# A change to a kernel

A Trainium2 kernel in raw Bass. Each change is traced through the code before it is run; then its result is given, and at the end why.

## The inputs

From the reference program:

~~~python
kernel_name = 'mk_conv_preact_d4_conv_nchw16_39d9e1'
~~~

The reference program's inputs, by name, type and shape:

~~~text
x: float32 [8, 16, 512, 512]
L0_conv_w_experts: float32 [3, 16, 16, 3, 3]
L0_conv_bias: float32 [16]
L0_conv_fc_w: float32 [3, 16]
L0_conv_fc_b: float32 [3]
L1_conv_weight: float32 [16, 16, 3, 3]
L2_conv_weight: float32 [16, 16, 3, 3]
L3_conv_filter_w: float32 [16, 16, 5]
~~~

## The kernel

This version passes the check below. Parts that the changes do not touch are left out, as marked.

~~~python
import concourse.bass as bass
from concourse import mybir
from contextlib import ExitStack
N_IMG, C, H, W = 8, 16, 512, 512
P = 128
ROWS = P // C
BLOCKS = 4
UNITS = H // (ROWS * BLOCKS)
Q = 32
LAYERS = 4
PAD = 2
WP = W + 2 * PAD
EARLY = 2
SLOTS = 4
HALF = BLOCKS // 2
TAPS = 3
EXPERTS = 3
SCRATCH = 4096
GROUP_EPS = 1e-5
SPLIT_SCALE = 64.0
SQUARE_COLS = 3 * TAPS * Q
DIAGONAL_TAPS = 5
WINDOW_COLS = 2 * TAPS * Q
DIAGONAL_COLS = WINDOW_COLS + 2 * DIAGONAL_TAPS * Q
WHOLE_FROM = 12
OUTER, INNER = (0, 3), (1, 2)
SQUARE_PIECES = [(0, -1, 1, 0), (0, 0, 3, C), (1, 5, 3, 0), (1, 8, 1, 3 * C)]
INNER_PIECES = [(0, 3), (1, 0)]
DIAGONAL_PIECES = [(0, 0, -1), (0, 1, 0), (0, 2, 1), (0, 3, 2), (1, 0, 1), (1, 1, 2), (1, 2, 3), (1, 3, 4)]
def build(nc, x, experts, bands, averages, small, out):
    fp32, fp16 = mybir.dt.float32, mybir.dt.float16
    ALU, ACT, AX = mybir.AluOpType, mybir.ActivationFunctionType, mybir.AxisListType
    EXTRA = [0, 1, 1, 0]
    STEPS = [2 * UNITS + n for n in EXTRA]
    W_COLS = [SQUARE_COLS, SQUARE_COLS, SQUARE_COLS, DIAGONAL_COLS]
    SMALL_STEPS = (5 + 2 * EARLY) * LAYERS + 6 + sum(EXTRA)
    DMA = 16
    ctx = ExitStack()
    with ctx:
        def sb(name, shape, dt):
            return ctx.enter_context(nc.sbuf_tensor(name, shape, dt))
        def sem(name):
            return ctx.enter_context(nc.semaphore(name))
        image = sb("image", [P, UNITS, BLOCKS, W], fp32)
        split = sb("split", [P, SLOTS, BLOCKS, 2, WP], fp16)
        windows = sb("windows", [P, 2, BLOCKS, 4, WP], fp16)
# ... lines 47 to 50 left out
        mixed_w = sb("mixed_w", [P, SQUARE_COLS], fp32)
        stats = sb("stats", [P, UNITS, BLOCKS, 6], fp32)
        group_avg = sb("group_avg_sb", [P, P], fp32)
        ones = sb("ones", [P, P], fp32)
# ... lines 55 to 67 left out
        top = sb("top", [P, 2], fp32)
        expd = sb("expd", [P, EXPERTS], fp32)
        total = sb("total", [P, 2], fp32)
        routing = sb("routing", [P, EXPERTS], fp32)
        psum = ctx.enter_context(nc.psum_tensor("psum", [P, 2, BLOCKS, W], fp32))
        fc_w, fc_b, bias = tiny[:, 0:EXPERTS], tiny[:, EXPERTS:2 * EXPERTS], tiny[:, 2 * EXPERTS:2 * EXPERTS + 1]
        mean_ps, var_ps, logit_ps = psum[:, 0, 0, 0:1], psum[:, 0, 1, 0:1], psum[:, 0, 2, 0:EXPERTS]
        waiting = [split[:, k, :, :, :].rearrange("p b s w -> p (b s w)")[:, 0:2 * BLOCKS * W].bitcast(fp32) for k in (2, 3)]
        stage = image[:, UNITS - 1, :, :].rearrange("p b w -> p (b w)")
        first_in = [sem(f"first_in{k}") for k in range(4)]
        x_in = [sem(f"x_in{k}") for k in range(4)]
        tail_in = [sem(f"unit{12 + k}_in") for k in range(4)]
        x_out = [sem(f"x_out{k}") for k in range(4)]
        moved = [sem("moved_14"), sem("moved_15")]
        windows_in = [sem(f"windows_in{k}") for k in range(4)]
        far_in = {k: sem(f"far_in{k}") for k in (0, 3)}
        row0_in = sem("row0_in")
        consts_in = sem("consts_in")
        bands_in = sem("bands_in")
        fixed_high = sem("fixed_high")
        fixed_low = sem("fixed_low")
        filled = sem("filled")
        high_done = sem("high_done")
        low_done = sem("low_done")
        split_done = sem("split_done")
        bias_done = sem("bias_done")
        conv_done = sem("conv_done")
        third_done = sem("third_done")
        y_third_done = sem("y_third_done")
        y_done = sem("y_done")
        stats_done = sem("stats_done")
# ... lines 99 to 110 left out
        mix_low = sem("mix_low")
        dve_step = sem("dve_step")
        block = ctx.enter_context(nc.Block())
        def halves(img, layer, i, k, h):
            return img * (2 * LAYERS * UNITS) + i * 8 + (2 * layer * UNITS + 2 * k + h)
        def step_in_layer(layer, i, k, h):
            first_unit = isinstance(i, int) and i == 0 and k == 0
            return 2 * k + h + (0 if first_unit else EXTRA[layer])
        def step(img, layer, i, k, h):
            return img * sum(STEPS) + i * 8 + (sum(STEPS[:layer]) + step_in_layer(layer, i, k, h) + 1)
        def edge_step(img, layer):
            return img * sum(STEPS) + (sum(STEPS[:layer]) + 3)
        def scalars_step(layer):
            return 5 * (layer + 1) + sum(2 * EARLY + EXTRA[l] + (6 if l == 0 else 0) for l in range(layer))
        def far_side(layer, u, k):
            return None if layer == 3 and u > 0 else {0: -1, 3: 1}.get(k)
        def far_dmas(layer, u, k):
            return 0 if far_side(layer, u, k) is None else 2 if layer < 3 else 1
        def near_dmas(layer, u, k):
            of_own_run = 8
            return of_own_run + (1 if layer == 3 and k in (0, 3) and far_side(layer, u, k) is None else 0)
        def windows_level(img, layer, i, k, dmas=near_dmas):
            def up_to(l, n):
                return dmas(l, k, k) + n * dmas(l, 4 + k, k)
            in_image = sum(up_to(l, 3) for l in range(LAYERS))
            before = sum(up_to(l, 3) for l in range(layer))
            return img * (DMA * in_image) + i * (DMA * dmas(layer, 4 + k, k)) + DMA * (before + up_to(layer, 0))
        def x_level(img, i):
            return img * (4 * BLOCKS * DMA) + (i * (BLOCKS * DMA) + BLOCKS * DMA)
        def x_in_level(img, i):
            return img * (3 * BLOCKS * DMA) + (i * (BLOCKS * DMA) + BLOCKS * DMA)
        def tail_level(img):
            return img * (BLOCKS * DMA) + BLOCKS * DMA
        def dram_rows(t, img, i, k, b):
            v = t[bass.ds(img, 1)].rearrange("o c (i k b r) w -> (o r) c i k b w", k=4, b=BLOCKS, r=ROWS)
            return v[:, :, bass.ds(i, 1), k, b, :]
        def image_block(i, k, b):
            return image[:, :, :, :].rearrange("p (i k) b w -> p i k b w", k=4)[:, bass.ds(i, 1), k, b, :]
        def image_half(i, k, h, n=HALF):
            v = image[:, :, :, :].rearrange("p u b w -> p (u b) w")
            return v[:, bass.ds(i * (4 * BLOCKS) + (k * BLOCKS + h * HALF), n), :]
        def runs(t, first, n, start, step_size, count, length):
            a = t[first:first + n]
            return bass.AP(a.tensor, a.offset + start, [[a.ap[0][0], n], [step_size, count], [1, length]])
        def sources(layer, u, k, side, first):
            at = lambda slot, b: (slot % SLOTS * BLOCKS + b) * (2 * WP)
            if side == 0:
                return [(0, BLOCKS, split, first, at(k, 0))]
            if side < 0:
                inside = (1, BLOCKS - 1, split, first, at(k, 0))
                if k > 0:
                    return [(0, BLOCKS, split, first, at(k, 0) - 2 * WP)]
                if u > 0:
                    return [(0, 1, split, first, at(SLOTS - 1, BLOCKS - 1)), inside]
                if layer == 0:
                    return [(0, 1, split, C, at(k, 0)), inside]
                return [(0, 1, wrap, 7 * C if layer < 3 else Q, 0), inside]
            inside = (0, BLOCKS - 1, split, first, at(k, 1))
            if k < 3:
                return [(0, BLOCKS, split, first, at(k, 1))]
            if u < UNITS - 1:
                return [inside, (BLOCKS - 1, 1, split, first, at(0, 0))]
            if layer == 0:
                return [inside, (BLOCKS - 1, 1, split, 6 * C, at(k, BLOCKS - 1))]
            return [inside, (BLOCKS - 1, 1, wrap, 0 if layer < 3 else Q, 0)]
        def fetch_windows(engine, done, layer, u, k, side, far=False):
            slot = k % 2 * BLOCKS * 4 * WP
            def share(first):
                return [run for run in sources(layer, u, k, side, first)
                        if far == (run[1] == 1 and side == far_side(layer, u, k))]
            if layer < 3:
                for window, row, n_rows, into in SQUARE_PIECES:
                    if row // ROWS == side:
                        for part in range(2):
                            for b, n, t, first, at in share(row % ROWS * C):
                                engine.dma_start(runs(windows, into + part * 4 * C, n_rows * C, slot + (b * 4 + window) * WP, 4 * WP, n, WP),
                                                 runs(t, first, n_rows * C, at + part * WP, 2 * WP, n, WP)).then_inc(done, DMA)
            else:
                for window, g, quadrant in DIAGONAL_PIECES:
                    if quadrant // 4 == side:
                        skew = 2 * (g - 1) - 3
                        c0 = max(0, -PAD - skew)
                        c1 = min(WP, W + PAD - skew)
                        length = c1 - c0 + (0 if (window, g) in INNER_PIECES and u < WHOLE_FROM else WP)
                        for b, n, t, first, at in share(quadrant % 4 * Q):
                            engine.dma_start(runs(windows, g * Q, Q, slot + (b * 4 + window * 2) * WP + c0, 4 * WP, n, length),
                                             runs(t, first, Q, at + c0 + skew + PAD, 2 * WP, n, length)).then_inc(done, DMA)
        @block.sync
        def _(sp):
            def store_unit(img, i, k):
                for b in range(BLOCKS):
                    sp.dma_start(dram_rows(out, img, i, k, b), image_block(i, k, b)).then_inc(x_out[k], DMA)
            def windows_step(img, layer, i, k, u):
# ... lines 204 to 209 left out
                sp.wait_ge(split_done, level)
                fetch_windows(sp, windows_in[k], layer, u, k, 0)
                fetch_windows(sp, windows_in[k], layer, u, k, -1)
                if u < UNITS - 1 and far_side(layer, u, k) != 1:
                    level = sp.to_reg(step(img, layer, i, k + 1, 0))
                    sp.wait_ge(bands_in, DMA)
                    sp.wait_ge(split_done, level)
                fetch_windows(sp, windows_in[k], layer, u, k, 1)
            def store_step(img, i, k):
                level = sp.to_reg(halves(img, 3, i, k, 2))
                sp.wait_ge(bands_in, DMA)
                sp.wait_ge(y_done, level)
                store_unit(img, i, k)
# ... lines 223 to 236 left out
            with sp.Fori(0, N_IMG) as img:
# ... lines 238 to 251 left out
                for u in range(4):
                    windows_step(img, 3, 0, u, u)
                    if u >= 2:
                        store_step(img, 0, u - 2)
                with sp.Fori(1, 3) as i:
                    for k in range(4):
                        windows_step(img, 3, i, k, 4 + k)
                        store_step(img, *((i, k - 2) if k >= 2 else (i - 1, k + 2)))
                for u in range(12, UNITS + 2):
                    if u < UNITS:
                        windows_step(img, 3, 3, u % 4, u)
                    store_step(img, *divmod(u - 2, 4))
                with sp.If(img < N_IMG - 1):
                    for n, k in enumerate((2, 3)):
                        level = sp.to_reg(x_level(img, 3))
# ... lines 267 to 270 left out
                        sp.wait_ge(tail_in[k], level)
                        sp.dma_start(image[:, UNITS - 2 + n, :, :].rearrange("p b w -> p (b w)"), waiting[n]).then_inc(moved[n], DMA)
            for k in range(4):
                sp.wait_ge(x_out[k], x_level(N_IMG - 1, 3))
        @block.gpsimd
        def _(pool):
            def pad_columns(layer, t):
                def col(w, n=1):
                    return t[..., PAD + w:PAD + w + n] if len(t.shape) == 3 else t[:, :, :, PAD + w:PAD + w + n]
                if layer == 3:
                    nc.gpsimd.memset(col(-2, 2), 0.0)
                    return nc.gpsimd.memset(col(W, 2), 0.0)
                left, right = (1, W - 2) if layer == 0 else (W - 1, 0)
                nc.gpsimd.tensor_copy(col(-1), col(left))
                return nc.gpsimd.tensor_copy(col(W), col(right))
            def pad_half(img, layer, i, k, h):
                level = pool.to_reg(step(img, layer, i, k, h))
                pool.wait_ge(filled, 1)
                pool.wait_ge(low_done, level)
                pad_columns(layer, split[:, k, HALF * h:HALF * h + HALF, :, :]).then_inc(split_done, 1)
            def far_step(img, layer, i, k, u):
                if u >= 2:
                    level = pool.to_reg(halves(img, layer, i, k - 1, 0))
                    pool.wait_ge(filled, 1)
                    pool.wait_ge(conv_done, level)
                if u == UNITS - 1 and EXTRA[layer]:
                    level = pool.to_reg(img * (2 * DMA) + layer * DMA)
                    pool.wait_ge(filled, 1)
                    pool.wait_ge(row0_in, level)
                if u == 0 and EXTRA[layer]:
                    level = pool.to_reg(edge_step(img, layer))
                elif k == 3 and u < UNITS - 1:
                    level = pool.to_reg(step(img, layer, i, k + 1, 0))
                else:
                    level = pool.to_reg(step(img, layer, i, k, 1))
                pool.wait_ge(filled, 1)
                pool.wait_ge(split_done, level)
                fetch_windows(pool, far_in[k], layer, u, k, far_side(layer, u, k), far=True)
            LOAD_LAG = 5
            def divmod_unit(i, k):
                return i + k // 4, k % 4
            def reload_step(img, i, k):
                with pool.If(img < N_IMG - 1):
                    level = pool.to_reg(x_level(img, i))
                    pool.wait_ge(filled, 1)
                    pool.wait_ge(x_out[k], level)
                    following = nc.s_assert_within(img + 1, 1, N_IMG - 1, skip_runtime_bounds_check_because="only images before the last come here")
                    for b in range(BLOCKS):
                        pool.dma_start(image_block(i, k, b), dram_rows(x, following, i, k, b)).then_inc(x_in[k], DMA)
            def inverse_root(n):
                pool.wait_ge(var_eps_done, n)
                nc.gpsimd.tensor_tensor(root[:, :], var_eps[:, :], minus_half[:, :], ALU.pow).then_inc(root_done, 1)
# ... lines 323 to 330 left out
            with pool.Fori(0, N_IMG) as img:
                for layer in range(LAYERS):
                    if layer > 0:
                        inverse_root(img * LAYERS + layer + 1)
                    for h in range(2):
                        pad_half(img, layer, 0, 0, h)
                    if EXTRA[layer]:
                        level = pool.to_reg(edge_step(img, layer))
                        pool.wait_ge(filled, 1)
                        pool.wait_ge(low_done, level)
                        pad_columns(layer, wrap[:, :, :]).then_inc(split_done, 1)
                    far_step(img, layer, 0, 0, 0)
                    for k in range(1, 4):
                        for h in range(2):
                            if layer == 0 and k >= 2:
                                level = pool.to_reg(step(img, layer, 0, k, h))
                                pool.wait_ge(filled, 1)
                                pool.wait_ge(high_done, level)
                                for col in (0, WP - 1):
                                    nc.gpsimd.memset(split[:, k, HALF * h:HALF * h + HALF, :, col:col + 1], 0.0)
                            pad_half(img, layer, 0, k, h)
                    def four_units(i, first):
                        for k in range(4):
                            for h in range(2):
                                pad_half(img, layer, i, k, h)
                                if layer < 3 and h == 0 and k == 0:
                                    far_step(img, layer, i - 1, 3, 7)
                                if layer < 3 and h == 0 and k == 1:
                                    far_step(img, layer, i, 0, 4)
                            if layer == 3 and not (first and k < LOAD_LAG - 4):
                                reload_step(img, *divmod_unit(i, k - LOAD_LAG))
                    four_units(1, True)
                    with pool.Fori(2, 4) as i:
                        four_units(i, False)
                    if layer < 3:
                        far_step(img, layer, 3, 3, UNITS - 1)
                    else:
                        reload_step(img, *divmod(11, 4))
                inverse_root(img * LAYERS + (LAYERS + 1))
        @block.scalar
        def _(act):
            def normalize(into, source, partitions=slice(0, P)):
                return nc.scalar.activation(into, source, ACT.Identity, bias=shift[partitions, :], scale=scale[partitions, :])
            def high_half(img, layer, i, k, h):
                source = image_half(i, k, h)
                if not (isinstance(i, int) and i == 0 and k < EARLY):
                    act.wait_ge(low_done, step(img, layer, i, k, h) - 2)
                    normalize(normed[:, step_in_layer(layer, i, k, h) % 2, :, :], source)
                normalize(split[:, k, HALF * h:HALF * h + HALF, 0, PAD:PAD + W], source).then_inc(high_done, 1)
            def high_unit(img, layer, i, k):
                act.wait_ge(conv_done, halves(img, layer, i - 1, k, 2))
                if k == 3 and layer < 3:
                    act.wait_ge(far_in[0], windows_level(img, layer, i, 0, far_dmas))
                else:
                    act.wait_ge(windows_in[(k + 1) % 4], windows_level(img, layer, i - 1 if k < 3 else i, (k + 1) % 4))
                for h in range(2):
                    high_half(img, layer, i, k, h)
                if layer == 0:
                    add_bias(img, i, k)
            def add_bias(img, i, k):
                level = act.to_reg(step(img, 0, i, k, 1))
                act.wait_ge(bands_in, DMA)
                act.wait_ge(high_done, level)
                if isinstance(i, int) and i == 0 and k < EARLY:
                    level = act.to_reg(step(img, 0, i, k, 1))
                    act.wait_ge(bands_in, DMA)
                    act.wait_ge(low_done, level)
                whole = image_half(i, k, 0, BLOCKS)
                nc.scalar.activation(whole, whole, ACT.Identity, bias=bias, scale=1.0).then_inc(bias_done, 1)
            def load_tail(img):
                following = nc.s_assert_within(img + 1, 1, N_IMG - 1, skip_runtime_bounds_check_because="only images before the last come here")
                for k in (0, 2, 3, 1):
                    if k < 2:
                        level = act.to_reg(x_level(img, 3))
                        act.wait_ge(bands_in, DMA)
                        act.wait_ge(x_out[k], level)
                    elif k == 2:
                        for side in (2, 3):
                            level = act.to_reg(windows_level(img, 3, 3, side))
                            act.wait_ge(bands_in, DMA)
                            act.wait_ge(windows_in[side], level)
                    for b in range(BLOCKS):
                        into = image_block(3, k, b) if k < 2 else waiting[k - 2][:, b * W:(b + 1) * W]
                        act.dma_start(into, dram_rows(x, following, 3, k, b)).then_inc(tail_in[k], DMA)
            act.wait_ge(bands_in, DMA)
            at = 0
            for layer in (1, 2, 3):
                nc.scalar.activation(weights[layer][:, 0, :], stage[:, at:at + W_COLS[layer]], ACT.Copy,
                                     scale=SPLIT_SCALE).then_inc(fixed_high, 1)
                at += W_COLS[layer]
            with act.Fori(0, N_IMG) as img:
                for layer in range(LAYERS):
                    act.wait_ge(dve_step, img * SMALL_STEPS + scalars_step(layer))
                    for k in range(4):
                        if layer == 0 and k >= 2:
                            with act.If(img > 0):
                                level = act.to_reg(img * DMA)
                                act.wait_ge(bands_in, DMA)
                                act.wait_ge(moved[k - 2], level)
                        high_half(img, layer, 0, k, 0)
                        if layer == 0 and k == 1:
                            act.wait_ge(top_done, img + 1)
                            nc.scalar.activation(expd[:, :], logits[:, :], ACT.Exp, bias=top[:, 1:2], scale=1.0,
                                                 accum_out=total[:, 0:1]).then_inc(exp_done, 1)
# ... lines 435 to 437 left out
                        if layer == 0 and k == EARLY - 1:
                            act.wait_ge(mixed_done, img + 1)
                            nc.scalar.copy(weights[0][:, 0, :], mixed_w[:, :]).then_inc(mix_high, 1)
                            for early in range(EARLY):
# ... lines 442 to 452 left out
        def _(dve):
            done = [0]
            def early_normalize(img, layer, k, h, edge=None):
                partitions = slice(0, P) if edge is None else edge
                if edge is not None:
                    dve.wait_ge(low_done, edge_step(img, layer) - 2)
                    into, source = normed[edge, 0, 0, :], image[edge, UNITS - 1, BLOCKS - 1, :]
                else:
                    if k > 0:
                        dve.wait_ge(low_done, step(img, layer, 0, k, h) - 2)
                    into, source = normed[:, step_in_layer(layer, 0, k, h) % 2, :, :], image_half(0, k, h)
                nc.vector.tensor_scalar(into, source, scale[partitions, :], shift[partitions, :],
                                        ALU.mult, ALU.add).then_inc(dve_step, 1)
                done[0] += 1
                return img * SMALL_STEPS + done[0]
            def low_half(img, layer, i, k, h):
                dve.wait_ge(high_done, step(img, layer, i, k, h))
                nc.vector.tensor_tensor(split[:, k, HALF * h:HALF * h + HALF, 1, PAD:PAD + W],
                                        normed[:, step_in_layer(layer, i, k, h) % 2, :, :],
                                        split[:, k, HALF * h:HALF * h + HALF, 0, PAD:PAD + W],
                                        ALU.subtract).then_inc(low_done, 1)
            def early_half(img, layer, k, h):
                dve.wait_ge(dve_step, early_normalize(img, layer, k, h))
                low_half(img, layer, 0, k, h)
            def first_unit(img, layer):
                normalized = [early_normalize(img, layer, 0, h) for h in range(2)]
                for h in range(2):
                    dve.wait_ge(dve_step, normalized[h])
                    low_half(img, layer, 0, 0, h)
            def low_unit(img, layer, i, k):
                low_half(img, layer, i, k, 0)
                low_half(img, layer, i, k, 1)
            def statistics(i, k, h):
                v = stats[:, :, :, :].rearrange("p u b s -> p (u b) s")
                for b in range(HALF):
                    block_no = i * (4 * BLOCKS) + (k * BLOCKS + h * HALF + b)
                    last = nc.vector.bn_stats(v[:, bass.ds(block_no, 1), :].rearrange("p o s -> p (o s)"),
                                              image[:, :, :, :].rearrange("p u b w -> p (u b) w")[:, bass.ds(block_no, 1), :].rearrange("p o w -> p (o w)"))
                last.then_inc(stats_done, 1)
            def output_half(img, layer, i, k, h, ahead=None):
                dve.wait_ge(conv_done, halves(img, layer, i, k, h + 1))
                if layer == 0:
                    dve.wait_ge(bias_done, img * UNITS + i * 4 + (k + 1))
                x_half = image_half(i, k, h)
                nc.vector.scalar_tensor_tensor(x_half, psum[:, k % 2, HALF * h:HALF * h + HALF, :], 1.0 / SPLIT_SCALE ** 2,
                                               x_half, ALU.mult, ALU.add).then_inc(y_done, 1)
                if ahead is not None:
                    low_half(img, layer, *ahead, h)
                if layer < 3:
                    dve.wait_ge(y_done, halves(img, layer, i, k, h + 1))
                    statistics(i, k, h)
            def output_unit(img, layer, i, k, ahead=None):
                output_half(img, layer, i, k, 0, ahead)
                output_half(img, layer, i, k, 1, ahead)
            def last_blocks(img, layer):
                for b in (2, 3):
# ... lines 509 to 512 left out
                    if layer == 0:
                        dve.wait_ge(bias_done, img * UNITS + UNITS)
                    x_block = image[:, UNITS - 1, b, :]
                    output = nc.vector.scalar_tensor_tensor(x_block, psum[:, 1, b, :], 1.0 / SPLIT_SCALE ** 2,
# ... lines 517 to 521 left out
                    else:
                        output.then_inc(y_done, 1)
                        dve.wait_ge(y_done, halves(img, layer, 3, 3, 2))
                        nc.vector.bn_stats(stats[:, UNITS - 1, b, :], x_block).then_inc(stats_done, 1)
            def next_statistics(img, *units):
                with dve.If(img < N_IMG - 1):
                    for i, k in units:
                        if isinstance(i, int) and i == 3:
                            dve.wait_ge(tail_in[k], tail_level(img))
                        else:
                            dve.wait_ge(x_in[k], x_in_level(img, i))
                        statistics(i, k, 0)
                        statistics(i, k, 1)
            def waiting_statistics(img):
                with dve.If(img < N_IMG - 1):
                    for n, k in enumerate((2, 3)):
                        dve.wait_ge(tail_in[k], tail_level(img))
                        for b in range(BLOCKS):
                            last = nc.vector.bn_stats(stats[:, UNITS - 2 + n, b, :], waiting[n][:, b * W:(b + 1) * W])
                            if b % HALF == HALF - 1:
                                last.then_inc(stats_done, 1)
            def last_statistics(img):
                with dve.If(img < N_IMG - 1):
                    dve.wait_ge(tail_in[1], tail_level(img))
                    statistics(3, 1, 0)
                    statistics(3, 1, 1)
                    level = dve.to_reg(halves(img, LAYERS, 4, 0, 0))
                    dve.wait_ge(consts_in, 3 * DMA)
                    dve.wait_ge(stats_done, level)
            def small(img, instruction):
                done[0] += 1
                instruction.then_inc(dve_step, 1)
                dve.wait_ge(dve_step, img * SMALL_STEPS + done[0])
            def partition_moments():
                nc.vector.bn_aggr(agg[:, :], stats[:, :, :, :].rearrange("p u b s -> p (u b s)")).then_inc(agg_done, 1)
            def partition_share(img, n):
                dve.wait_ge(mean_done, n)
                nc.vector.tensor_copy(mean[:, :], mean_ps)
                small(img, nc.vector.tensor_tensor(dev[:, :], agg[:, 0:1], mean_ps, ALU.subtract))
                nc.vector.scalar_tensor_tensor(var_p[:, :], dev[:, :], dev[:, :], agg[:, 1:2],
                                               ALU.mult, ALU.add).then_inc(var_p_done, 1)
            def add_eps(n):
                dve.wait_ge(var_done, n)
                nc.vector.tensor_scalar(var_eps[:, :], var_ps, GROUP_EPS, None, ALU.add).then_inc(var_eps_done, 1)
            def scalars(img, n):
                dve.wait_ge(root_done, n)
                small(img, nc.vector.scalar_tensor_tensor(newton[:, 0:1], root[:, :], var_eps[:, :], root[:, :],
                                                          ALU.mult, ALU.mult))
                small(img, nc.vector.tensor_scalar(newton[:, 1:2], newton[:, 0:1], -0.5, 1.5, ALU.mult, ALU.add))
                small(img, nc.vector.scalar_tensor_tensor(scale[:, :], root[:, :], SPLIT_SCALE, newton[:, 1:2],
                                                          ALU.mult, ALU.mult))
                small(img, nc.vector.scalar_tensor_tensor(shift[:, :], mean[:, :], -1.0, scale[:, :],
                                                          ALU.mult, ALU.mult))
            at = 0
            for layer in (1, 2, 3):
# ... lines 577 to 579 left out
                at += W_COLS[layer]
            for u in range(UNITS):
                i, k = divmod(u, 4)
                dve.wait_ge(first_in[k], x_level(0, i))
                statistics(i, k, 0)
                statistics(i, k, 1)
            dve.wait_ge(consts_in, 3 * DMA)
            dve.wait_ge(stats_done, 2 * UNITS)
            partition_moments()
            partition_share(0, 1)
            add_eps(1)
            scalars(0, 1)
            with dve.Fori(0, N_IMG) as img:
                for layer in range(LAYERS):
                    if layer > 0:
                        level = dve.to_reg(halves(img, layer, 4, 0, 0))
                        dve.wait_ge(consts_in, 3 * DMA)
                        dve.wait_ge(stats_done, level)
                        n = img * LAYERS + (layer + 1)
                        partition_moments()
                        partition_share(img, n)
                        add_eps(n)
                        scalars(img, n)
                    if layer == 0:
                        nc.vector.tensor_scalar(zed[:, :], fc_w, dev[:, :], scale[:, :], ALU.mult, ALU.mult).then_inc(zed_done, 1)
                        first_unit(img, layer)
                        dve.wait_ge(logit_done, img + 1)
                        small(img, nc.vector.scalar_tensor_tensor(logits[:, :], logit_ps, 1.0 / (SPLIT_SCALE * ROWS), fc_b,
                                                             ALU.mult, ALU.add))
                        small(img, nc.vector.reduce_max(top[:, 0:1], logits[:, :], AX.X))
                        nc.vector.tensor_scalar(top[:, 1:2], top[:, 0:1], -1.0, None, ALU.mult).then_inc(top_done, 1)
                        early_half(img, layer, 1, 0)
                        dve.wait_ge(exp_done, img + 1)
                        small(img, nc.vector.reciprocal(total[:, 1:2], total[:, 0:1]))
                        small(img, nc.vector.tensor_scalar(routing[:, :], expd[:, :], total[:, 1:2], SPLIT_SCALE, ALU.mult, ALU.mult))
                        small(img, nc.vector.tensor_scalar(mixed_w[:, :], expert_w[:, 0, :], routing[:, 0:1], None, ALU.mult))
                        small(img, nc.vector.scalar_tensor_tensor(mixed_w[:, :], expert_w[:, 1, :], routing[:, 1:2], mixed_w[:, :],
                                                             ALU.mult, ALU.add))
                        nc.vector.scalar_tensor_tensor(mixed_w[:, :], expert_w[:, 2, :], routing[:, 2:3], mixed_w[:, :],
                                                       ALU.mult, ALU.add).then_inc(mixed_done, 1)
                        dve.wait_ge(mix_high, img + 1)
                        nc.vector.tensor_tensor(weights[0][:, 1, :], mixed_w[:, :], weights[0][:, 0, :],
                                                ALU.subtract).then_inc(mix_low, 1)
                        early_half(img, layer, 1, 1)
                    else:
                        first_unit(img, layer)
                        if EXTRA[layer]:
                            edge = slice(3 * Q, 4 * Q)
                            dve.wait_ge(dve_step, early_normalize(img, layer, 0, 0, edge))
                            dve.wait_ge(high_done, edge_step(img, layer))
                            nc.vector.tensor_tensor(wrap[edge, 1, PAD:PAD + W], normed[edge, 0, 0, :],
                                                    wrap[edge, 0, PAD:PAD + W], ALU.subtract).then_inc(low_done, 1)
                        early_half(img, layer, 1, 0)
                        early_half(img, layer, 1, 1)
                    low_unit(img, layer, 0, 2)
                    def four_units(i, first):
                        for k in range(4):
                            output_unit(img, layer, i, k, (i, 3) if k == 0 else (i + 1, k - 1))
                            if layer == 3 and (k >= 3 or not first):
                                next_statistics(img, (i, k - 3) if k >= 3 else (i - 1, k + 1))
                    four_units(0, True)
                    with dve.Fori(1, 3) as i:
                        four_units(i, False)
                    output_unit(img, layer, 3, 0, (3, 3))
# ... lines 644 to 662 left out
        def _(pe):
            PRODUCTS = ((0, 0), (0, 1), (1, 0))
            def inner_products(layer, k, b, q):
                w = weights[layer][:, :, :].rearrange("p s (m t n) -> p s m t n", m=3, n=Q)
                return [(w[:, w_part, q, t, :], split[:, k, b, x_part, PAD + t - 1:PAD + t - 1 + W])
                        for t in range(TAPS) for w_part, x_part in PRODUCTS]
            def outer_products(layer, k, b, q):
                w = weights[layer][:, :, :].rearrange("p s (m t n) -> p s m t n", m=3, n=Q)
                return [(w[:, w_part, 0, t, :], windows[:, k % 2, b, OUTER.index(q), PAD + t - 1:PAD + t - 1 + W])
                        for t in range(TAPS) for w_part in range(2)]
            def diagonal_products(k, b, q, whole):
                w = weights[3][:, :, 0:WINDOW_COLS].rearrange("p s (m t n) -> p s m t n", m=2, n=Q)
                own = weights[3][:, 0, WINDOW_COLS:].rearrange("p (m t n) -> p m t n", m=2, n=Q)
                first = 3 - 2 * (q % 2)
                from_block = q in INNER and not whole
                products = [(w[:, w_part, q % 2, t, :], windows[:, k % 2, b, q // 2 * 2 + x_part, first + t - 1:first + t - 1 + W])
                            for t in range(TAPS) for w_part, x_part in PRODUCTS if not (from_block and x_part)]
                if from_block:
                    products += [(own[:, INNER.index(q), t, :], split[:, k, b, 1, t:t + W]) for t in range(DIAGONAL_TAPS)]
                return products
            def multiply(k, b, products):
                last = None
                for n in range(max(len(p) for p in products.values())):
                    for q, p in products.items():
                        if n < len(p):
                            last = nc.tensor.matmul(psum[Q * q:Q * q + Q, k % 2, b, :], *p[n], start=(n == 0), stop=(n == len(p) - 1),
                                                    tile_position=(0, Q * q), skip_group_check=True)
                return last
            def inner_unit(img, layer, k):
                for h in range(2):
                    pe.wait_ge(split_done, step(img, layer, 0, k, h))
                    for b in range(HALF * h, HALF * h + HALF):
                        multiply(k, b, {q: inner_products(layer, k, b, q) for q in INNER})
            def conv_unit(img, layer, i, k, with_inner=True, whole=False):
                first = isinstance(i, int) and i == 0
                if not (first and k < 2):
                    for h in range(2):
                        pe.wait_ge(y_done, halves(img, layer, i, k - 2, h + 1))
                if with_inner and not whole:
                    pe.wait_ge(split_done, step(img, layer, i, k, 1))
                pe.wait_ge(windows_in[k], windows_level(img, layer, i, k))
                if far_side(layer, 0 if first and k == 0 else 4 + k, k) is not None:
                    pe.wait_ge(far_in[k], windows_level(img, layer, i, k, far_dmas))
                for b in range(BLOCKS):
                    if layer == 3:
                        products = {q: diagonal_products(k, b, q, whole) for q in range(4)}
                    else:
                        products = {q: outer_products(layer, k, b, q) for q in OUTER}
                        if with_inner:
                            products.update({q: inner_products(layer, k, b, q) for q in INNER})
                    last = multiply(k, b, products)
                    if b % HALF == HALF - 1:
                        last.then_inc(conv_done, 1)
                    elif layer < 3 and k == 3 and b == 2:
                        last.then_inc(third_done, 1)
            def group_averages(n):
                pe.wait_ge(agg_done, n)
                nc.tensor.matmul(mean_ps, group_avg[:, :], agg[:, 0:1], start=True, stop=True).then_inc(mean_done, 1)
                pe.wait_ge(var_p_done, n)
                nc.tensor.matmul(var_ps, group_avg[:, :], var_p[:, :], start=True, stop=True).then_inc(var_done, 1)
            group_averages(1)
            with pe.Fori(0, N_IMG) as img:
                for layer in range(LAYERS):
                    if layer == 0:
                        pe.wait_ge(zed_done, img + 1)
                        nc.tensor.matmul(logit_ps, ones[:, :], zed[:, :], start=True, stop=True).then_inc(logit_done, 1)
                        pe.wait_ge(mix_low, img + 1)
                    else:
                        group_averages(img * LAYERS + (layer + 1))
                    pe.wait_ge(dve_step, img * SMALL_STEPS + scalars_step(layer))
                    if layer < 3:
                        inner_unit(img, layer, 0)
                        inner_unit(img, layer, 1)
                    for k in range(4):
                        conv_unit(img, layer, 0, k, with_inner=layer == 3 or k >= 2)
                    with pe.Fori(1, 4 if layer < 3 else WHOLE_FROM // 4) as i:
                        for k in range(4):
                            conv_unit(img, layer, i, k)
                    if layer == 3:
                        for k in range(4):
                            conv_unit(img, layer, WHOLE_FROM // 4, k, whole=True)
                pe.wait_ge(y_done, halves(img, 3, 3, 3, 0))
                group_averages(img * LAYERS + (LAYERS + 1))
                pe.wait_ge(y_done, halves(img, 3, 3, 3, 2))
def lay_out(L0_conv_w_experts, L0_conv_bias, L0_conv_fc_w, L0_conv_fc_b, L1_conv_weight, L2_conv_weight, L3_conv_filter_w):
    import numpy as np
    def window(w):
        m = np.zeros((2, 4, C, TAPS, 2, C), np.float32)
        for out_row in range(2):
            for kh in range(3):
                m[:, out_row + kh, :, :, out_row, :] = w[:, :, kh, :].transpose(1, 2, 0)
        return m.reshape(P, TAPS * Q)
    def inner(w, q):
        m = np.zeros((ROWS, C, TAPS, 2, C), np.float32)
        for out_row in range(2):
            for kh in range(3):
                m[2 * q + out_row + kh - 1, :, :, out_row, :] = w[:, :, kh, :].transpose(1, 2, 0)
        return m.reshape(P, TAPS * Q)
    def square(w):
        return np.concatenate([window(w)] + [inner(w, q) for q in INNER], axis=1)
# ... lines 763 to 789 left out
def kernel(x, L0_conv_w_experts, L0_conv_bias, L0_conv_fc_w, L0_conv_fc_b, L1_conv_weight, L2_conv_weight, L3_conv_filter_w):
# ... lines 791 to 798 left out
    aps = [nc.dram_tensor(n, a.shape, mybir.dt.from_np(a.dtype), kind="ExternalInput").ap() for n, a in arrays.items()]
    out = nc.dram_tensor("out", (N_IMG, C, H, W), mybir.dt.float32, kind="ExternalOutput").ap()
# ... lines 801 to 804 left out
~~~

## The check

Each version is built for the chip and then run in the instruction-level simulator with its race detector on. The run must end, and the outputs must be finite and agree with the reference within bounds. A version can fail by a data race, a semaphore race, a deadlock, NaN or inf, wrong values, a read of memory that it has not written, or a refusal by the build. The simulator fills memory that was never written with NaN and refuses most reads of bytes that still belong to an earlier tile. The race detector takes semaphore waits and drains, with what follows from them, as order. Queue order serves between TensorE's matmuls and transposes, except in the row-tile case below; on another engine it does not order a compute instruction's write after an earlier compute instruction's read, whatever the distance. It also counts as data races, when nothing orders them, two engines on one PSUM bank and 32-partition quadrant, reads included; two matmuls from different row tiles of one tiling mode into one bank and quadrant; and two Pool instructions in which different Q7 cores both read or both write the same 16 partitions, the cores being counted from each operand's start partition. A wait on an engine's compute instruction covers its earlier compute instructions. Most reads of SBUF or PSUM bytes last written under another tensor's name are refused, padding included.

## Change 1, to the kernel above

~~~diff
--- before.py
+++ after.py
@@ -22,7 +22,7 @@
 DIAGONAL_TAPS = 5
 WINDOW_COLS = 2 * TAPS * Q
 DIAGONAL_COLS = WINDOW_COLS + 2 * DIAGONAL_TAPS * Q
-WHOLE_FROM = 12
+WHOLE_FROM = 14
 OUTER, INNER = (0, 3), (1, 2)
 SQUARE_PIECES = [(0, -1, 1, 0), (0, 0, 3, C), (1, 5, 3, 0), (1, 8, 1, 3 * C)]
 INNER_PIECES = [(0, 3), (1, 0)]
@@ -80,7 +80,7 @@
         x_out = [sem(f"x_out{k}") for k in range(4)]
         moved = [sem("moved_14"), sem("moved_15")]
         windows_in = [sem(f"windows_in{k}") for k in range(4)]
-        far_in = {k: sem(f"far_in{k}") for k in (0, 3)}
+        far_in = [sem(f"far_in{k}") for k in range(4)]
         row0_in = sem("row0_in")
         consts_in = sem("consts_in")
         bands_in = sem("bands_in")
@@ -123,12 +123,15 @@
         def scalars_step(layer):
             return 5 * (layer + 1) + sum(2 * EARLY + EXTRA[l] + (6 if l == 0 else 0) for l in range(layer))
         def far_side(layer, u, k):
-            return None if layer == 3 and u > 0 else {0: -1, 3: 1}.get(k)
+            return None if layer == 3 and u > 0 else 1 if k == 3 else -1
         def far_dmas(layer, u, k):
-            return 0 if far_side(layer, u, k) is None else 2 if layer < 3 else 1
+            if far_side(layer, u, k) is None:
+                return 0
+            if u == 0:
+                return 2 if layer < 3 else 1
+            return 4 if k in (0, 3) else 2
         def near_dmas(layer, u, k):
-            of_own_run = 8
-            return of_own_run + (1 if layer == 3 and k in (0, 3) and far_side(layer, u, k) is None else 0)
+            return 8 + (0 if k in (1, 2) else 2 if layer < 3 else 1) - far_dmas(layer, u, k)
         def windows_level(img, layer, i, k, dmas=near_dmas):
             def up_to(l, n):
                 return dmas(l, k, k) + n * dmas(l, 4 + k, k)
@@ -177,7 +180,7 @@
             slot = k % 2 * BLOCKS * 4 * WP
             def share(first):
                 return [run for run in sources(layer, u, k, side, first)
-                        if far == (run[1] == 1 and side == far_side(layer, u, k))]
+                        if far == (side == far_side(layer, u, k) and (u > 0 or run[1] == 1))]
             if layer < 3:
                 for window, row, n_rows, into in SQUARE_PIECES:
                     if row // ROWS == side:
@@ -293,7 +296,7 @@
                     level = pool.to_reg(halves(img, layer, i, k - 1, 0))
                     pool.wait_ge(filled, 1)
                     pool.wait_ge(conv_done, level)
-                if u == UNITS - 1 and EXTRA[layer]:
+                if u in (1, UNITS - 1) and EXTRA[layer]:
                     level = pool.to_reg(img * (2 * DMA) + layer * DMA)
                     pool.wait_ge(filled, 1)
                     pool.wait_ge(row0_in, level)
@@ -349,14 +352,14 @@
                                 for col in (0, WP - 1):
                                     nc.gpsimd.memset(split[:, k, HALF * h:HALF * h + HALF, :, col:col + 1], 0.0)
                             pad_half(img, layer, 0, k, h)
+                            if layer < 3 and h == 0 and k > 1:
+                                far_step(img, layer, 0, k - 1, k - 1)
                     def four_units(i, first):
                         for k in range(4):
                             for h in range(2):
                                 pad_half(img, layer, i, k, h)
-                                if layer < 3 and h == 0 and k == 0:
-                                    far_step(img, layer, i - 1, 3, 7)
-                                if layer < 3 and h == 0 and k == 1:
-                                    far_step(img, layer, i, 0, 4)
+                                if layer < 3 and h == 0:
+                                    far_step(img, layer, *((i - 1, 3, 7) if k == 0 else (i, k - 1, 4 + k - 1)))
                             if layer == 3 and not (first and k < LOAD_LAG - 4):
                                 reload_step(img, *divmod_unit(i, k - LOAD_LAG))
                     four_units(1, True)
@@ -379,10 +382,11 @@
                 normalize(split[:, k, HALF * h:HALF * h + HALF, 0, PAD:PAD + W], source).then_inc(high_done, 1)
             def high_unit(img, layer, i, k):
                 act.wait_ge(conv_done, halves(img, layer, i - 1, k, 2))
-                if k == 3 and layer < 3:
-                    act.wait_ge(far_in[0], windows_level(img, layer, i, 0, far_dmas))
+                behind, k_behind = (i - 1, k + 1) if k < 3 else (i, 0)
+                if far_side(layer, 4 + k_behind, k_behind) == -1:
+                    act.wait_ge(far_in[k_behind], windows_level(img, layer, behind, k_behind, far_dmas))
                 else:
-                    act.wait_ge(windows_in[(k + 1) % 4], windows_level(img, layer, i - 1 if k < 3 else i, (k + 1) % 4))
+                    act.wait_ge(windows_in[k_behind], windows_level(img, layer, behind, k_behind))
                 for h in range(2):
                     high_half(img, layer, i, k, h)
                 if layer == 0:
@@ -608,7 +612,7 @@
                                                              ALU.mult, ALU.add))
                         small(img, nc.vector.reduce_max(top[:, 0:1], logits[:, :], AX.X))
                         nc.vector.tensor_scalar(top[:, 1:2], top[:, 0:1], -1.0, None, ALU.mult).then_inc(top_done, 1)
-                        early_half(img, layer, 1, 0)
+                        next_normed = early_normalize(img, layer, 1, 0)
                         dve.wait_ge(exp_done, img + 1)
                         small(img, nc.vector.reciprocal(total[:, 1:2], total[:, 0:1]))
                         small(img, nc.vector.tensor_scalar(routing[:, :], expd[:, :], total[:, 1:2], SPLIT_SCALE, ALU.mult, ALU.mult))
@@ -617,6 +621,8 @@
                                                              ALU.mult, ALU.add))
                         nc.vector.scalar_tensor_tensor(mixed_w[:, :], expert_w[:, 2, :], routing[:, 2:3], mixed_w[:, :],
                                                        ALU.mult, ALU.add).then_inc(mixed_done, 1)
+                        dve.wait_ge(dve_step, next_normed)
+                        low_half(img, layer, 0, 1, 0)
                         dve.wait_ge(mix_high, img + 1)
                         nc.vector.tensor_tensor(weights[0][:, 1, :], mixed_w[:, :], weights[0][:, 0, :],
                                                 ALU.subtract).then_inc(mix_low, 1)
@@ -701,7 +707,7 @@
                 if with_inner and not whole:
                     pe.wait_ge(split_done, step(img, layer, i, k, 1))
                 pe.wait_ge(windows_in[k], windows_level(img, layer, i, k))
-                if far_side(layer, 0 if first and k == 0 else 4 + k, k) is not None:
+                if far_side(layer, k if first else 4 + k, k) is not None:
                     pe.wait_ge(far_in[k], windows_level(img, layer, i, k, far_dmas))
                 for b in range(BLOCKS):
                     if layer == 3:
@@ -735,12 +741,12 @@
                         inner_unit(img, layer, 1)
                     for k in range(4):
                         conv_unit(img, layer, 0, k, with_inner=layer == 3 or k >= 2)
-                    with pe.Fori(1, 4 if layer < 3 else WHOLE_FROM // 4) as i:
+                    with pe.Fori(1, 4 if layer < 3 else 3) as i:
                         for k in range(4):
                             conv_unit(img, layer, i, k)
                     if layer == 3:
                         for k in range(4):
-                            conv_unit(img, layer, WHOLE_FROM // 4, k, whole=True)
+                            conv_unit(img, layer, 3, k, whole=12 + k >= WHOLE_FROM)
                 pe.wait_ge(y_done, halves(img, 3, 3, 3, 0))
                 group_averages(img * LAYERS + (LAYERS + 1))
                 pe.wait_ge(y_done, halves(img, 3, 3, 3, 2))
~~~

### Trace

1. The hunks in order.
- `WHOLE_FROM` 12→14: fetch length of `INNER_PIECES`, and the layer 3 products of units 12 and 13.
- `far_in`: four semaphores instead of two.
- `far_side`: -1 for k=0,1,2 and +1 for k=3. `far_dmas` and `near_dmas` get new counts.
- `share`: for u>0 every run of the far side goes to the Pool queue.
- `far_step`: `row0_in` is also waited for at u=1.
- Pool loops: `far_step` for k=1,2 as well, after the next unit's first pad.
- `high_unit`: waits `far_in[k_behind]` where that unit's side -1 is far.
- DVE layer 0: `early_half(1,0)` is split around the mixing of weights.
- PE: `far_in` is waited for by every k, and `whole=12 + k >= WHOLE_FROM`.

2. DMA counts, layers 0-2. `SQUARE_PIECES` gives side 0 two pieces × 2 parts = 4 DMAs, side -1 one piece × 2 parts per run, side +1 the same.
- u=0, k=0: side -1 has two runs. The one-block run is far (2), the inside run near (2). Near is 4+2+2=8; the formula gives 8+2-2=8, far 2.
- k=0, u>0: far 2 runs × 2 = 4, near 4+2=6; formula 8+2-4=6.
- k=1,2: far 2, near 4+2=6; formula 8+0-2=6.
- k=3: side +1 has two runs, far 4, near 4+2=6; formula 6. Unit 15 also has two runs, so 4.

The counts agree.

3. Layer 3. `DIAGONAL_PIECES` gives side 0 six, side -1 one, side +1 one. u=0: far 1, near 6+1+1=8; formula 8+1-1. k=0, u>0: 6+2+1=9; formula 9. k=1,2: 8. k=3: 6+1+2=9. At u>0 `far_side` is None, and PE's `far_side(layer, k if first else 4 + k, k)` is None for k=1..3 of the first trip. No wait there lacks increments.

4. Does the far DMA of u=1 or 2 read complete data? Its source for k>0 starts at `at(k, 0) - 2 * WP`: slot k-1 block 3, then slot k blocks 0-2. The level is `step(img, layer, i, k, 1)`, which covers both halves of unit k and all earlier pads. It is issued after pad (k+1, 0), so that level has already been incremented.

5. Does it overwrite windows that PE still reads? For u>=2 the wait is `halves(..., k - 1, 0)`, so all convs through u-2, the last user of slot k%2. For u=1 there is no such wait. Its pads of this layer follow the layer's scalars. In layers 1-3 those follow all `stats_done`, so conv 15. In layer 0 of a later image they follow the trailing `group_averages`, which PE issues after conv 15; a wait on it covers the earlier matmuls. Ordered.

6. Split slot reuse. `high_unit` of u overwrites unit u-4. Its readers include conv u-4, unit u-4's own windows, unit u-5's side +1, and unit u-3's side -1. `conv_done` of u-4 covers the first three, since PE waited for both `windows_in` and `far_in`. For the fourth:
- k=0: unit behind has k=1, far, waits `far_in[1]`.
- k=1: `far_in[2]`.
- k=2: unit behind has k=3, whose side -1 is near, waits `windows_in[3]`.
- k=3: `far_in[0]`, level at (i, 0).

The near DMAs of u-3 touch slots of u-3 and u-2 only, so for their own reads dropping their wait frees nothing early.

7. Row 0. Does the removed wait on `windows_in[1]` leave the copy of row 0 from slot 0 unordered with the ACT write of unit 4? The copy itself is among unprinted lines. Pool now waits `row0_in` before the DMAs of unit 1, levels 16 and 32 of image 0 for layers 1 and 2; ACT waits for those DMAs through `far_in[1]`. The chain holds. Could Pool hang there? It stops after pad (2,0) of that layer, so anything on SP through unit 1's windows, which need up to `step(..., 2, 0)`, can run. The exact place of the copy is left out, and is not guessed at.

8. Cycles. The first new stop is `far_step` of unit 2, after pad (3,0), waiting for conv 0. Conv 0 needs far unit 0 (issued), near windows needing pad (1,0), and mixed weights: all earlier. In a middle trip, unit 9: Pool has padded (10,0) and waits for convs through 7. Low (10,0) comes after output (7,0) on DVE, so conv 7 half 0 is already done, and half 1 needs only PE. ACT high 10 waits for far 7's unit through `windows_in[3]` and conv 6. Conv 9 needs far 9, behind low (10,0), behind conv 7 half 0. At the end, far 14 comes after pad (15,0), and far 15 after the loop waits for convs through 13. No cycle in the printed lines.

9. Semaphore levels. `far_in[1]` of unit 1 is awaited by PE and by ACT at high 4. Its next increments, unit 5, follow convs through 3 and pad (5,1), which follows ACT's wait. `far_in[2]`: ACT waits at high 5, next increments after pad (6,1). `far_in[3]` has only PE, and unit 7's DMAs follow conv 5. The last trip's units 13 and 14 are waited for by PE before the next layer's pads. No wait can be met by later increments.

10. DVE. `early_normalize(1,0)` writes `normed[:, 0]` after low (0,0), at the same place in the `dve_step` count as before, so `SMALL_STEPS` and `scalars_step` stay right. `low_half(0,1,0)` is delayed past `mixed_done`. Does ACT need that low to reach exp or the weight copy? The printed high half (1,0) is early, without a `low_done` wait, and precedes exp. Early `add_bias` comes after `mix_high`. ACT's high (2,0) reuses `normed` 0 and waits for low (1,0). Normalization of (1,1) uses half 1 after low (0,1). Closed.

11. `WHOLE_FROM`. Units 12 and 13 skip the low part of inner windows, and `diagonal_products` takes it from `split[:, k, b, 1]`, slots 0 and 1. PE waits `split_done` for them since `whole` is false. Outer quadrants that meet stale finite low rows do so as in units 2-11, where the same pieces are short. The prefetch `waiting` lies in slots 2 and 3, whose units 14 and 15 are still whole. Slots 0 and 1 are next written in layer 0 of the next image, after scalars that need the trailing mean matmul, behind conv 13 in PE order. SP's unit numbers 12-15 are Python integers, so both sides agree.

12. Weighing. Nothing printed fails. The riskiest new access is the Pool-queue read of slot k-1 block 3 beside ACT's rewrite of that slot, closed by `act.wait_ge(far_in[k_behind], ...)`. What remains open is only the unprinted row 0 copy and its place. A pass is forecast.

Verdict before the run: it passes the check (chance of passing: 86 in 100).

### Result

The version passed the check.

## Why change 1 passed

A near version failed with a data race:

~~~text
RaceCondition: Single-core race (core 0)
WRITE(split) without proper synchronization with prior op READ(split) that updates row0_in to 16, but this WRITE only waited on row0_in >= 0. The prior op is SDMA packets on HWDGE queue of SP (qSPDynamicHW) engines 0,1,2,3,4,5,6,7,8,9,10,11,12,13,14,15 (#174 on engine 0).
Prior Instruction I-368 :  SP DMACopy out=[dt.float16@wrap_set:[[1032, 16], [1, 1032]]] in=[dt.float16@split_set:[[16512, 16], [1, 1032]]] queue=qSPDynamicHW mode=Copy oob_is_err=True cce_op=AluOpType.bypass single_packet=False ant_dge_precooked=False  update:S[row0_in]+=16
[cut]
~~~

From that version to this one:

~~~diff
--- before.py
+++ after.py
@@ -297,5 +297,5 @@
                     pool.wait_ge(filled, 1)
                     pool.wait_ge(conv_done, level)
-                if u == UNITS - 1 and EXTRA[layer]:
+                if u in (1, UNITS - 1) and EXTRA[layer]:
                     level = pool.to_reg(img * (2 * DMA) + layer * DMA)
                     pool.wait_ge(filled, 1)
~~~

The riskiest place is slot 0 of `split` in layers 1 and 2. The near version's message names an SP DMA that reads `split` into `wrap`, updates `row0_in` to 16, and is followed by a `split` write that had only waited for `row0_in >= 0`. The message cuts off the writer; likely it is ACT's `normalize(split[:, k, ...` for unit 4.

Before the change, `high_unit` at k=0 waited on `windows_in[1]`, which SP's DMAs raise. How that covered the row 0 copy lies in left-out lines. Now it waits on `far_in[1]`, raised by DMAs from the Pool queue. Nothing on that path waited for the copy at u=1.

The differing line, `if u in (1, UNITS - 1) and EXTRA[layer]`, makes Pool wait for `row0_in` at `img * (2 * DMA) + layer * DMA`: 16 for layer 1 and 32 for layer 2 in image 0. The chain is copy, `row0_in`, Pool, DMAs of unit 1, `far_in[1]`, ACT.

The deciding rule is the check's: only semaphore waits and drains, and what follows from them, order a write after another queue's read. The Trainium skill's DMA page likewise names the completion semaphore at its full count as the ordering an author has.

On a chip. No chip run of this version is shown, and a pass in the simulator leaves that open.

The trace in hindsight. The forecast was right. Step 7 decided it: it asked whether ACT's write of unit 4 loses its order after the row 0 copy, and closed it with the `row0_in` wait.

Step 8 is false in "The first new stop is `far_step` of unit 2". In layers 1 and 2 it is unit 1, after pad (2,0), with the added `row0_in` wait, as step 7 itself says. No cycle follows from it.

Step 10's place of the early `add_bias` and step 11's treatment of stale low rows lean on left-out lines. Step 7 left the copy's own place open. The pass settles these doubts for the simulator.

To carry over. When a wait is moved to a semaphore that another queue's DMAs raise, list every read the old wait covered through its issuer's earlier waits, and check that the new issuer or the writing engine itself waits for each, directly or through a chain, such as a side copy with its own semaphore.
